# A change to a kernel

A Trainium2 kernel in Tile. Each change is traced through the code before it is run; then its result is given, and at the end why.

## The inputs

From the reference program:

~~~python
kernel_name = 'mk_gnn_ffn_d1_gnn_r8_6b59af'
~~~

The reference program's inputs, by name, type and shape:

~~~text
x: float32 [1250, 512]
src: int32 [20000]
dst: int32 [20000]
L0_gnn_Wq: float32 [512, 2048]
L0_gnn_bq: float32 [2048]
L0_gnn_Wk: float32 [512, 2048]
L0_gnn_bk: float32 [2048]
L0_gnn_Wv: float32 [512, 2048]
L0_gnn_bv: float32 [2048]
L0_gnn_Wskip: float32 [512, 2048]
L0_gnn_bskip: float32 [2048]
L0_gnn_Wlin: float32 [2048, 512]
L0_gnn_blin: float32 [512]
L0_gnn_gamma: float32 [512]
L0_gnn_beta: float32 [512]
L0_ffn_and_w1: float32 [160, 160]
L0_ffn_and_b1: float32 [160]
L0_ffn_and_w2: float32 [160, 160]
L0_ffn_and_b2: float32 [160]
L0_ffn_or_w1: float32 [160, 160]
L0_ffn_or_b1: float32 [160]
L0_ffn_or_w2: float32 [160, 160]
L0_ffn_or_b2: float32 [160]
L0_ffn_xor_w1: float32 [160, 160]
L0_ffn_xor_b1: float32 [160]
L0_ffn_xor_w2: float32 [160, 160]
L0_ffn_xor_b2: float32 [160]
~~~

## The kernel

This version passes the check below. Parts that the changes do not touch are left out, as marked.

~~~python
from contextlib import ExitStack
import concourse.bass as bass
import concourse.tile as tile
from concourse import mybir
from concourse._compat import with_exitstack
F = mybir.dt.float32
R = mybir.dt.float32r
H = mybir.dt.float16
B = mybir.dt.bfloat16
I = mybir.dt.int32
AF = mybir.ActivationFunctionType
OP = mybir.AluOpType
AX = mybir.AxisListType
N, D, NH, HC, E = 1250, 512, 4, 2048, 20000
KC = D // 128
TN = 125
NT = N // TN
GD = 8
EW = 128
NB = E // EW
NC, CN, CG = 4, 313, 44
NG = NC * CG
NQ = NG // 4
NS = NG * GD
NU = NS // 128
PAIRS = [(0,)] + [(t, t + 1) for t in range(1, NU, 2)]
EPS = 1e-5
BIG = 1e30
ROUND = float(1.5 * 2 ** 23)
def rows(ap, offset, pattern):
    return bass.AP(tensor=ap.tensor, offset=ap.offset + offset, ap=pattern)
@with_exitstack
def graph_ffn(ctx, tc, x, src, dst, WqT, WkT, WvT, WskT, Wlin, bias4, blin,
# ... lines 34 to 36 left out
    const = ctx.enter_context(tc.tile_pool(name="const", bufs=1))
    dram = ctx.enter_context(tc.tile_pool(name="dram", bufs=1, space=bass.MemoryType.DRAM))
    PS = bass.MemoryType.PSUM
    def copy_act(o, i, **k):
        act.activation(o, i, AF.Identity, **k)
    def mm3(o, lh, ll, rh, rl, first, last):
        pe.matmul(o, lh, rh, start=first, stop=False)
        pe.matmul(o, lh, rl, start=False, stop=False)
        pe.matmul(o, ll, rh, start=False, stop=last)
    table = dram.tile([N, 2 * D], H, name="table")
    dstp = dram.tile([NB + 2, EW], I, name="dstp")
    srcp = dram.tile([NB + 2, EW], I, name="srcp")
    pd = dram.tile([10, 128], F, name="pd")
    bnd = dram.tile([2, 256], F, name="bnd")
    reld = dram.tile([2, 128, EW], H, name="reld")
    psp = ctx.enter_context(ExitStack())
    ps = psp.enter_context(tc.tile_pool(name="ps", bufs=1, space=PS))
    m16 = ctx.enter_context(tc.tile_pool(name="m16", bufs=1, side="right"))
    mhi = m16.tile([128, KC, NH + 1, D], H, name="mhi")
    mlo = m16.tile([128, KC, NH + 1, D], H, name="mlo")
    warm = mlo[:, 0, 0, :]
    dve.memset(warm, 0.0)
    pw = ps.tile([128, D], F, name="b6")
    for k in range(8):
        pe.matmul(pw, warm[:, :128], warm, start=True, stop=True)
    idxT = const.tile([128, 256], I, name="idxT")
    jp = idxT[:, :128]
    pool.iota(jp, pattern=[[1, 128]], base=0, channel_multiplier=-1)
    identf = const.tile([128, 128], F, name="identf")
    dve.tensor_scalar(identf, jp, 0.0, None, op0=OP.is_equal)
    identh = const.tile([128, 128], H, name="identh")
    dve.tensor_scalar(identh, jp, 0.0, None, op0=OP.is_equal)
    pid = const.tile([128, 1], I, name="pid")
    pool.iota(pid, pattern=[[1, 1]], base=0, channel_multiplier=1)
    t8 = const.tile([128, 2], I, name="t8")
    dve.tensor_scalar(t8[:, 0:1], pid, 2, 7, op0=OP.logical_shift_right, op1=OP.bitwise_and)
    dve.tensor_scalar(t8[:, 1:2], pid, 3, None, op0=OP.bitwise_and)
    drow = const.tile([128, 1], F, name="drow")
    dve.tensor_copy(drow, t8[:, 0:1])
    hcol = const.tile([128, 1], F, name="hcol")
    dve.tensor_copy(hcol, t8[:, 1:2])
    h4 = const.tile([128, NH], F, name="h4")
    pool.iota(h4, pattern=[[1, NH]], base=0, channel_multiplier=0, allow_small_or_imprecise_dtypes=True)
    hmask = const.tile([128, NH], F, name="hmask")
    dve.tensor_scalar(hmask, h4, hcol, None, op0=OP.is_equal)
    s32 = const.tile([128, 4], I, name="s32")
    dve.tensor_scalar(s32[:, 0:1], pid, 31, None, op0=OP.bitwise_and)
    dve.tensor_scalar(s32[:, 1:2], pid, 5, None, op0=OP.logical_shift_right)
    s32f = const.tile([128, 2], F, name="s32f")
    dve.tensor_copy(s32f, s32[:, :2])
    selq = const.tile([128, 128], F, name="selq")
    pool.iota(selq, pattern=[[1, 32], [0, NH]], base=0, channel_multiplier=0, allow_small_or_imprecise_dtypes=True)
    dve.tensor_scalar(selq, selq, s32f[:, 0:1], None, op0=OP.is_equal)
    blk = const.tile([128, 4], F, name="blk")
    dve.tensor_scalar(blk, h4, s32f[:, 1:2], None, op0=OP.is_equal)
    zer = const.tile([128, 16], F, name="zer")
    dve.memset(zer, 0.0)
    g8 = const.tile([128, 2], F, name="g8")
    pool.iota(g8, pattern=[[128 * GD, 2]], base=0, channel_multiplier=GD, allow_small_or_imprecise_dtypes=True)
    d8 = const.tile([128, GD], F, name="d8")
    pool.iota(d8, pattern=[[1, GD]], base=0, channel_multiplier=0, allow_small_or_imprecise_dtypes=True)
    nthr = const.tile([128, 10], F, name="nthr")
    pool.iota(nthr, pattern=[[128, 10]], base=0, channel_multiplier=1, allow_small_or_imprecise_dtypes=True)
    w16 = const.tile([128, 4, 16], F, name="w16")
    pool.iota(w16, pattern=[[0, 4], [1, 16]], base=-16, channel_multiplier=0, allow_small_or_imprecise_dtypes=True)
    i16 = const.tile([128, 16], F, name="i16")
    pool.iota(i16, pattern=[[1, 16]], base=0, channel_multiplier=0, allow_small_or_imprecise_dtypes=True)
    gam = const.tile([128, D], F, name="gam")
    bet = const.tile([128, D], F, name="bet")
    w2b = const.tile([128, 480], F, name="w2b")
    b2b = const.tile([128, 2, 3], F, name="b2b")
    w18 = const.tile([18, 480], R, name="w18")
    bvW = const.tile([128, D], F, name="bvW")
    c0b = const.tile([128, D], F, name="c0b")
    slot = const.tile([128, 3, 16], F, name="slot")
    sloti = const.tile([128, 2, 16], I, name="sloti")
    seen = const.tile([1, 1], I, name="seen")
    sbT = const.tile([128, 4, NU], F, name="sbT")
    nrm = const.tile([128, NH, 2, 3], F, name="nrm")
    nrv = const.tile([128, 3, NH, 2], F, name="nrv")
    scA = const.tile([128, 2, NH], F, name="scA")
    scM = const.tile([128, 2, NH + 1], F, name="scM")
    scB = const.tile([128, 4, NH], F, name="scB")
    scR = const.tile([128, 3], F, name="scR")
    scO = const.tile([128, 2], F, name="scO")
    scZ = const.tile([128, NH], F, name="scZ")
    ubs = const.tile([128, KC, NH], F, name="ubs")
    bqk = const.tile([128, NH], F, name="bqk")
    XN = {c: const.tile([128, 2 * KC, 256], H, name=f"xn{c}") for c in range(2)}
    XV = {}
    a16p = ctx.enter_context(ExitStack())
    a16 = a16p.enter_context(tc.tile_pool(name="a16", bufs=1, side="right"))
    ahi = a16.tile([128, KC, NH, D], H, name="ahi")
    alo = a16.tile([128, KC, NH, D], H, name="alo")
    wb16 = a16.tile([128, KC, 2, NH], H, name="wb16")
    stg = ctx.enter_context(ExitStack())
    st = stg.enter_context(tc.tile_pool(name="st", bufs=4, side="left"))
    s1p = stg.enter_context(ExitStack())
    s1 = s1p.enter_context(tc.tile_pool(name="s1", bufs=1, side="left"))
    ones = st.tile([128, 128], F, name="ones", bufs=1)
    dve.memset(ones, 1.0)
    def bank(k, shape, dt=F):
        return ps.tile(shape, dt, name=f"b{k}" if k < 7 else "misc")
    squares = []
    nraw = [0]
    def raw_tile():
        nraw[0] += 1
        k = nraw[0] % 5
        if k < 2:
            return XN[k].bitcast(F).rearrange("p a (b c) -> p (a b) c", c=128).rearrange("p (t k) c -> p t (k c)", t=2)
        return st.tile([128, 2, D], F, name="raw", bufs=3)
    def load_pair(w, r0, side, sq, bias=(), diag=None):
# ... lines 149 to 154 left out
        hi = st.tile([128, 2, D], R, name=side + "hi")
        lo = st.tile([128, 2, D], R, name=side + "lo")
# ... lines 157 to 159 left out
        for b in bias:
            bias_sum(b[0], raw, *b[1:])
        return hi, lo
    def square():
        while squares:
            raw, sq = squares.pop(0)
            jk = st.tile([128, 2 * D], B, name="jk", bufs=1)
            act.activation(jk, raw.rearrange("p t d -> p (t d)"), AF.Square, accum_out=sq)
    bqs = st.tile([128, NH, KC, 16], R, name="bqs", bufs=1)
    bks = st.tile([128, NH, KC, 16], R, name="bks", bufs=1)
    blr = st.tile([1, D], F, name="blr", bufs=1)
    pool.dma_start(blr, blin)
    brow = s1.tile([64, 128], F, name="pk")
    pool.dma_start(brow, bias4)
    last = s1.tile([1, NB], I, name="last")
    pool.dma_start(last, rows(dst, EW - 1, [[E, 1], [EW, NB]]))
    NPAD = (NB + 2) * EW - E
    pool.dma_start(dstp.rearrange("(o a) b -> o (a b)", o=1)[:, :E], dst.rearrange("(o a) -> o a", o=1))
    pool.dma_start(srcp.rearrange("(o a) b -> o (a b)", o=1)[:, :E], src.rearrange("(o a) -> o a", o=1))
    padi = s1.tile([1, 2, 2 * EW], I, name="cur")
    pool.memset(padi[:, 0], 2000)
    pool.memset(padi[:, 1], 0)
    for k, e in enumerate((dstp, srcp)):
        pool.dma_start(e.rearrange("(o a) b -> o (a b)", o=1)[:, E:], padi[:, k, :NPAD])
    pcol = bank(7, [128, 64])
    pe.transpose(pcol, brow, identf[:64, :64])
    colf = s1.tile([128, 4, NH, KC], F, name="colf")
    dve.tensor_copy(colf.rearrange("p a b c -> p (a b c)"), pcol)
    zb = s1.tile([128, NH * KC * 16], F, name="oth")
    dve.memset(zb, 0.0)
    for v, tl in ((0, bqs), (1, bks)):
        dve.tensor_copy(tl.rearrange("p a b c -> p (a b c)"), zb)
        for h in range(NH):
            r = 8 * v + 2 * h
            dve.tensor_copy(tl[:, h, :, r], colf[:, v, h, :])
            dve.tensor_sub(tl[:, h, :, r + 1], colf[:, v, h, :], tl.bitcast(F)[:, h, :, r])
    def bias_sum(acc, raw, v, h, c):
        for t in range(2):
            b = colf[:, v, h, c + t:c + t + 1]
            if h == c == t == 0:
                dve.tensor_scalar(acc, raw[:, t], b, None, op0=OP.mult)
            else:
                dve.scalar_tensor_tensor(acc, raw[:, t], b, acc, op0=OP.mult, op1=OP.add)
    bsq = s1.tile([128, 3, NH, KC], F, name="bsq")
    dve.tensor_mul(bsq[:, :2], colf[:, :2], colf[:, :2])
    dve.tensor_scalar(bsq[:, 0], bsq[:, 0], 1.0 / D, None, op0=OP.mult)
    dve.tensor_scalar(bsq[:, 1], bsq[:, 1], 1.0 / 64, None, op0=OP.mult)
    dve.tensor_reduce(nrm[:, :, :, 2].rearrange("p h k -> p k h"), bsq[:, :2], axis=AX.X, op=OP.add)
    dve.tensor_mul(bsq[:, 2], colf[:, 0], colf[:, 1])
    bqc = s1.tile([128, NH], F, name="bqc")
    dve.tensor_reduce(bqc, bsq[:, 2], axis=AX.X, op=OP.add)
    def bound(dst, k, a, b):
        t = s1.tile([128, 4], F, name="bnd", bufs=2)
        ti = t.bitcast(I)
        dve.tensor_mul(t[:, 0:1], a, b)
        dve.tensor_scalar(t[:, 0:1], t[:, 0:1], 1e-30, 1e30, op0=OP.max, op1=OP.min)
        dve.tensor_scalar(ti[:, 1:2], ti[:, 0:1], 23, None, op0=OP.logical_shift_right)
        dve.tensor_scalar(ti[:, 1:2], ti[:, 1:2], 129.0, None, op0=OP.add)
        di = dst.bitcast(I)
        dve.tensor_scalar(di[:, 1, k:k + 1], ti[:, 1:2], 1, 23, op0=OP.logical_shift_right,
                          op1=OP.logical_shift_left)
        dve.tensor_scalar(di[:, 0, k:k + 1], di[:, 1, k:k + 1], -1.0, float((254 + 15) << 23), op0=OP.mult,
                          op1=OP.add)
    def sums(src_, n, k=7):
        p = bank(k, [128, n])
        pe.matmul(p, ones, src_, start=True, stop=True)
        return p
    def newton(v, y, a):
        dve.tensor_scalar(y.bitcast(I), v.bitcast(I), -0.5, float(0x5F3759DF), op0=OP.mult, op1=OP.add)
        c = 1.0
        for _ in range(3):
            if v.shape[-1] == 1:
                dve.scalar_tensor_tensor(a, y, v, y, op0=OP.mult, op1=OP.mult)
            else:
                dve.tensor_mul(a, y, y)
                dve.tensor_mul(a, a, v)
            dve.scalar_tensor_tensor(y, a, 3.0 * c * c, y, op0=OP.subtract, op1=OP.mult)
            c *= -2.0 * c * c
        return 1.0 / c
    def norm_in():
        XS = {}
        def load(b):
            if b < NT // 2:
                XS[b] = s1.tile([TN, 2, D], F, name="xs", bufs=2)
                pool.dma_start(XS[b], x[2 * b * TN:2 * (b + 1) * TN, :].rearrange("(t p) d -> p t d", p=TN))
# ... lines 245 to 247 left out
        for b in range(NT // 2):
            mv = s1.tile([TN, 2, 2], F, name="mv", bufs=2)
            nr = s1.tile([TN, 3, 2], F, name="nr", bufs=2)
            xs = XS.pop(b)
            for k in range(2):
                bs = s1.tile([TN, 6], F, name="bs", bufs=2)
# ... lines 254 to 261 left out
            pk = s1.tile([TN, 2, 2, D], H, name="pk")
# ... lines 263 to 269 left out
    def plan():
        g16 = s1.tile([128, 128], F, name="g16")
        pool.iota(g16, pattern=[[1, 16], [0, GD]], base=0, channel_multiplier=0, allow_small_or_imprecise_dtypes=True)
        gq = s1.tile([128, 3], I, name="gq")
        dve.tensor_scalar(gq[:, 0:1], pid, 15, None, op0=OP.bitwise_and)
        dve.tensor_scalar(gq[:, 1:2], pid, 4, None, op0=OP.logical_shift_right)
        dve.tensor_scalar(gq[:, 2:3], pid, 7, None, op0=OP.bitwise_and)
        gf = s1.tile([128, 3], F, name="gf")
        dve.tensor_copy(gf, gq)
        dve.tensor_scalar(g16, g16, gf[:, 0:1], None, op0=OP.is_equal)
        gm = s1.tile([128, 8], F, name="gm")
        dve.tensor_scalar(gm, d8, gf[:, 1:2], None, op0=OP.is_equal)
        ck = s1.tile([NC * GD, 8], F, name="ck")
        cki = s1.tile([NC * GD, 2], I, name="cki")
        dve.tensor_scalar(cki[:, 0:1], pid[:NC * GD, :], 3, None, op0=OP.logical_shift_right)
        dve.tensor_scalar(cki[:, 1:2], pid[:NC * GD, :], 7, None, op0=OP.bitwise_and)
        dve.tensor_copy(ck[:, 0:2], cki)
        dve.tensor_scalar(ck[:, 2:3], ck[:, 0:1], float(-CN), float(N), op0=OP.mult, op1=OP.add)
        dve.tensor_scalar(ck[:, 2:3], ck[:, 2:3], float(CN), -1.0, op0=OP.min, op1=OP.add)
        dve.tensor_sub(ck[:, 2:3], ck[:, 2:3], ck[:, 1:2])
        dve.tensor_scalar(ck[:, 4:8], h4[:NC * GD, :], ck[:, 0:1], None, op0=OP.is_equal)
        cn = s1.tile([NC, 1], F, name="cn")
        dve.tensor_scalar(cn, pid[:NC, :], float(CN), None, op0=OP.mult)
        dm = s1.tile([128, GD], F, name="dm")
        dve.tensor_scalar(dm, d8, gf[:, 2:3], None, op0=OP.is_equal)
        lastf = s1.tile([1, NB], F, name="junk")
        dve.tensor_copy(lastf, last)
        pb = bank(6, [128, NB])
        pe.matmul(pb, ones[:1, :], lastf, start=True, stop=True)
        lb = s1.tile([128, NB], H, name="lb")
        copy_act(lb, pb)
        junk = s1.tile([128, NB], F, name="junk")
        yield
        def count(o, e, thr):
            w = e.shape[-1]
            dve.scalar_tensor_tensor(junk[:, :w], e, thr, one_w[:, :w], op0=OP.is_lt, op1=OP.mult, accum_out=o)
        one_w = s1.tile([128, NB], B, name="one_w")
        dve.memset(one_w, 1.0)
        pc = s1.tile([128, 2, 10], F, name="pc")
# ... lines 309 to 312 left out
        pi = s1.tile([128, 10], I, name="pi")
        dve.tensor_copy(pi, pc[:, 0])
        pw = s1.tile([128, 10, EW], I, name="wi")
        for t in range(10):
            pool.indirect_dma_start(out=pw[:, t, :], out_offset=None, in_=dstp,
                                    in_offset=bass.IndirectOffsetOnAxis(ap=pi[:, t:t + 1], axis=0))
        for _ in range(4):
            yield
        for t in range(10):
            count(pc[:, 1, t:t + 1], pw[:, t, :], nthr[:, t:t + 1])
            if t % 5 == 4:
                yield
        dve.scalar_tensor_tensor(pc[:, 1], pc[:, 0], float(EW), pc[:, 1], op0=OP.mult, op1=OP.add)
        sp.dma_start(pd.rearrange("t p -> p t"), pc[:, 1])
        w = CN + 1
        pn = s1.tile([NC * GD, 5, w], F, name="wi")
        io, nx = pn[:NC, 2], pn[:NC, 3]
        pool.dma_start(pn[:, 0, :], rows(pd, 0, [[CN, NC], [0, GD], [1, w]]))
        pool.dma_start(pn[:, 1, :], rows(pd, 1, [[CN, NC], [1, GD], [1, w]]))
        pool.iota(pn[:, 2, :], pattern=[[1, w]], base=0, channel_multiplier=0, allow_small_or_imprecise_dtypes=True)
        pool.tensor_scalar(pn[:, 4, :], pn[:, 2, :], ck[:, 2:3], 1e6, op0=OP.is_gt, op1=OP.mult)
        for _ in range(3):
            yield
        dve.tensor_add(pn[:, 1, :], pn[:, 1, :], pn[:, 4, :])
        dve.scalar_tensor_tensor(pn[:, 4, :], pn[:, 1, :], float(EW), pn[:, 0, :], op0=OP.subtract, op1=OP.is_le)
        pt = bank(6, [NC, w])
        pe.matmul(pt, ck[:, 4:8], pn[:, 4, :], start=True, stop=True)
        dve.tensor_add(nx, pt, io)
        yield
        for k in range(2):
            pool.dma_start(bnd[k].rearrange("(a b) -> a b", b=16), zer[:16, :16])
        cu = s1.tile([NC, CG + 1], F, name="cu")
        dve.memset(cu[:, 0:1], 0.0)
        for k in range(CG):
            a, b = min(k, CN), min(GD * k, CN) + 1
            dve.scalar_tensor_tensor(pn[:NC, 4, a:b], io[:, a:b], cu[:, k:k + 1], nx[:, a:b], op0=OP.is_equal,
                                     op1=OP.mult, accum_out=cu[:, k + 1:k + 2])
            if k % 4 == 3:
                yield
        bn = s1.tile([NC, 2, CG], F, name="bn")
        dve.tensor_sub(bn[:, 1, :], cu[:, 1:], cu[:, :CG])
        dve.tensor_scalar(bn[:, 0, :], cu[:, :CG], cn, None, op0=OP.add)
        for k in range(2):
            sp.dma_start(bnd[k, :NG].rearrange("(c s) -> c s", s=CG), bn[:, k, :])
        bc = s1.tile([128, 2, 2], F, name="bc")
        sp.dma_start(bc, rows(bnd, 0, [[1, 128], [256, 2], [128, 2]]))
        for _ in range(4):
            yield
        bi = s1.tile([128, 2], I, name="bi")
        dve.tensor_copy(bi, bc[:, 0, :])
        wp = s1.tile([128, 2], F, name="wp")
        for g in range(2):
            pool.indirect_dma_start(out=wp[:, g:g + 1], out_offset=None, in_=rows(pd, 0, [[1, 1280], [1, 1]]),
                                    in_offset=bass.IndirectOffsetOnAxis(ap=bi[:, g:g + 1], axis=0))
        for _ in range(4):
            yield
        ci = s1.tile([128, 2], I, name="ci")
        dve.tensor_copy(ci, wp)
        wi = s1.tile([128, 2, 2, EW], I, name="wi")
        for a, tb in enumerate((dstp, srcp)):
            for g in range(2):
                pool.indirect_dma_start(out=wi[:, g, a, :], out_offset=None, in_=tb,
                                        in_offset=bass.IndirectOffsetOnAxis(ap=ci[:, g:g + 1], axis=1))
        for _ in range(4):
            yield
        rel = s1.tile([128, 2, EW], H, name="rel")
# ... lines 379 to 381 left out
        ge = s1.tile([128, 2, EW], H, name="ge")
        dve.tensor_scalar(ge, rel, 0.0, None, op0=OP.is_ge)
        cs = s1.tile([128, 2], F, name="cs")
        for g in range(2):
            dve.scalar_tensor_tensor(junk[:, :EW], rel[:, g, :], bc[:, 1, g:g + 1], ge[:, g, :], op0=OP.is_lt,
                                     op1=OP.mult, accum_out=cs[:, g:g + 1])
        pt = sums(cs, 2, 6)
        fl = s1.tile([128, 1], F, name="fl")
        dve.tensor_reduce(fl, pt, axis=AX.X, op=OP.add)
        dve.tensor_scalar(fl, fl, float(E), None, op0=OP.is_equal)
        yield
        dve.tensor_copy(seen, fl[:1, :])
        dve.tensor_sub(bc[:, 0, :], bc[:, 0, :], g8)
        dve.scalar_tensor_tensor(bc[:, 0, :], bc[:, 0, :], fl, g8, op0=OP.mult, op1=OP.add)
        dve.tensor_scalar(bc[:, 1, :], bc[:, 1, :], float(GD), fl, op0=OP.subtract, op1=OP.mult)
        dve.tensor_scalar(bc[:, 1, :], bc[:, 1, :], float(GD), None, op0=OP.add)
        v8 = s1.tile([128, GD], F, name="v8", bufs=2)
        sl = s1.tile([128, 2, 2, GD], F, name="sl")
        for g in range(2):
            dve.tensor_scalar(sl[:, g, 0], d8, bc[:, 0, g:g + 1], None, op0=OP.add)
            dve.tensor_scalar(sl[:, g, 1], sl[:, g, 0], float(N), None, op0=OP.is_lt)
            dve.scalar_tensor_tensor(v8, d8, bc[:, 1, g:g + 1], sl[:, g, 1], op0=OP.is_lt, op1=OP.mult)
            dve.tensor_mul(sl[:, g, 0], sl[:, g, 0], v8)
# ... lines 405 to 407 left out
        def to_slots(v, n, k0):
            mv = s1.tile([128, 2, n, 8, GD], F, name=f"mv{n}")
            for g in range(2):
                dve.tensor_tensor(mv[:, g], v[:, g, :, None, :].to_broadcast([128, n, 8, GD]),
                                  gm[:, None, :, None].to_broadcast([128, n, 8, GD]), op=OP.mult)
            p = bank(6, [128, 2, n, 8, GD])
            for g in range(2):
                pe.matmul(p[:, g].rearrange("p k t d -> p (k t d)"), g16, mv[:, g].rearrange("p k t d -> p (k t d)"),
                          start=True, stop=True)
            for g in range(2):
                dve.tensor_tensor(mv[:, g], p[:, g], dm[:, None, None, :].to_broadcast([128, n, 8, GD]), op=OP.mult)
                dve.tensor_reduce(slot[:, k0:k0 + n, 8 * g:8 * g + 8], mv[:, g], axis=AX.X, op=OP.add)
        to_slots(sl, 2, 0)
        dve.tensor_copy(sloti, slot[:, :2, :])
        yield
        srch = s1.tile([128, 2, EW], H, name="srch")
        copy_act(srch, wi[:, :, 1, :])
        pt = bank(6, [128, 2, 128], H)
        for g in range(2):
            pe.transpose(pt[:, g, :], srch[:, g, :], identh)
        copy_act(idxT, pt.rearrange("p a b -> p (a b)"))
        yield
        ct = s1.tile([128, 2, 1, GD], F, name="ct")
        for g in range(2):
            for d in range(GD):
                dve.scalar_tensor_tensor(junk[:, :EW], rel[:, g, :], float(d), one_w[:, :EW], op0=OP.is_equal,
                                         op1=OP.mult, accum_out=ct[:, g, 0, d:d + 1])
            yield
        dve.tensor_scalar(ct, ct, 1.0, None, op0=OP.min)
        to_slots(ct, 1, 2)
        yield
    def ffn_weights():
        w1r = s1.tile([18, 480], F, name="pk")
# ... lines 441 to 451 left out
        hi = s1.tile([18, 480], R, name="xs", bufs=2)
        dve.tensor_copy(hi, w1r)
        lo = s1.tile([18, 480], F, name="xs", bufs=2)
        dve.tensor_sub(lo, w1r, hi.bitcast(F))
        pm = s1.tile([18, 3], F, name="pm")
# ... lines 457 to 465 left out
    def scales_a(pub):
        rw = st.tile([16, D], F, name="raw", bufs=3)
        copy_act(rw, pub)
        pt = bank(7, [128, KC, 16])
        for i in range(KC):
            pe.transpose(pt[:, i, :], rw[:, i * 128:(i + 1) * 128], identf[:16, :16])
        b = s1.tile([128, 2, KC, NH], F, name="bcol")
        for k in range(2):
            dve.tensor_reduce(b[:, k], pt[:, :, 8 * k:8 * k + 8].rearrange("p i (h l) -> p i h l", l=2), axis=AX.X, op=OP.add)
        for k, c in enumerate((2.0 ** -5, 2.0 ** -3, 8.0)):
            dve.tensor_scalar(scB[:, k], scA[:, 0], c, None, op0=OP.mult)
        dve.tensor_scalar(scB[:, 3], scA[:, 1], 2.0 ** -18 / float(D) ** 0.5, None, op0=OP.mult)
        def each(k):
            return scB[:, None, k].to_broadcast([128, KC, NH])
        dve.tensor_mul(ubs, b[:, 0], each(0))
        dve.tensor_mul(b[:, 1], b[:, 1], each(1))
        dve.tensor_copy(wb16[:, :, 0, :], b[:, 1])
        dve.tensor_sub(wb16[:, :, 1, :], b[:, 1], wb16[:, :, 0, :])
        t = s1.tile([128, NH], F, name="hm")
        dve.tensor_mul(t, scB[:, 3], hmask)
        dve.tensor_reduce(scR[:, 0:1], t, axis=AX.X, op=OP.add)
        dve.tensor_scalar(scR[:, 1:2], scR[:, 0:1], -1.0, None, op0=OP.mult)
        pq = sums(bqc, NH)
        dve.tensor_mul(bqk, pq, scB[:, 2])
    def chain(*gs):
        for g in gs:
            yield from g
    plan_work = chain(plan())
    norm_work = chain(norm_in(), ffn_weights())
    def advance(g, n=1):
        for _ in range(n):
            next(g, None)
    def evac(hi, lo, p, s):
        copy_act(hi, p, scale=s)
        dve.scalar_tensor_tensor(lo, p, s, hi, op0=OP.mult, op1=OP.subtract)
    LP, MV, MW, MS = {}, {}, {}, {}
    def load_a(u):
        h, c2 = divmod(u, 2)
        r0 = h * D + c2 * 256
        LP[u] = (load_pair(WqT, r0, "L", nrm[:, h, 0, c2:c2 + 1]), load_pair(WkT, r0, "R", nrm[:, h, 1, c2:c2 + 1]))
    def load_first():
        raw = [raw_tile() for _ in range(2)]
        pr = [[st.tile([128, 2, D], R, name=side + k) for k in ("hi", "lo")] for side in "LR"]
        for t in range(2):
            for r, (hi, lo), w in zip(raw, pr, (WqT, WkT)):
                sp.dma_start(r[:, t], w[128 * t:128 * t + 128, :])
                copy_act(hi[:, t], r[:, t])
                dve.tensor_sub(lo[:, t], r[:, t], hi[:, t].bitcast(F))
        for k in range(2):
            squares.append((raw[k], nrm[:, 0, k, 0:1]))
        LP[0] = pr
    def load_v(h, c2):
        r0 = h * D + c2 * 256
        MV[h, c2] = load_pair(WvT, r0, "L", nrv[:, 0, h, c2:c2 + 1])
        MW[h, c2] = load_pair(Wlin, r0, "R", nrv[:, 1, h, c2:c2 + 1],
                              [(bvW, 2, h, 2 * c2), (c0b, 3, h, 2 * c2)], 2 * c2 if h == 0 else None)
    def load_s(h, c2):
        MS[h, c2] = load_pair(WskT, h * D + c2 * 256, "L", nrv[:, 2, h, c2:c2 + 1])
    load_first()
    load_a(1)
    square()
    pub = bank(5, [16, D])
    nb = 0
    for h in range(NH):
        pa = [bank((nb + i) % 5, [128, D]) for i in range(KC)]
        nb += KC
        for c2 in range(2):
            u = 2 * h + c2
            if u + 2 < 2 * NH:
                load_a(u + 2)
            else:
                load_v(0, u + 2 - 2 * NH)
            if u >= 2 * NH - 2:
                square()
            (qh, ql), (kh, kl) = LP.pop(u)
            for c in range(2):
                cc = 2 * c2 + c
                f, e = (h == 0 and cc == 0), (h == NH - 1 and cc == KC - 1)
                if cc == KC - 1:
                  with tc.high_priority(offset=150):
                    p = sums(nrm[:, h].rearrange("p a b -> p (a b)"), 6)
                    n2 = s1.tile([128, 2], F, name="n2", bufs=2)
                    dve.tensor_reduce(n2, p.rearrange("p (a b) -> p a b", b=3), axis=AX.X, op=OP.add)
                    bound(scA, h, n2[:, 0:1], n2[:, 1:2])
                for i in range(KC):
                    s = slice(i * 128, (i + 1) * 128)
                    mm3(pa[i], qh[:, c, s], ql[:, c, s], kh[:, c], kl[:, c], cc == 0, cc == KC - 1)
                pe.matmul(pub, bqs[:, h, cc, :], kh[:, c], start=f, stop=False)
                pe.matmul(pub, bqs[:, h, cc, :], kl[:, c], start=False, stop=False)
                pe.matmul(pub, bks[:, h, cc, :], qh[:, c], start=False, stop=False)
                pe.matmul(pub, bks[:, h, cc, :], ql[:, c], start=False, stop=e)
                if cc == KC - 1:
                  with tc.high_priority(offset=150):
                    for i in range(KC):
                        evac(ahi[:, i, h, :], alo[:, i, h, :], pa[i], scA[:, 0, h:h + 1])
                if c == 1:
                    square()
                advance(norm_work)
                advance(plan_work, 4)
    advance(norm_work)
    scales_a(pub)
    psk = [bank(2 + i, [128, D]) for i in range(KC)]
    nb = 0
    for h in range(NH):
        pairs = [MV.pop((h, k)) for k in range(2)], [MW.pop((h, k)) for k in range(2)]
        V = [(a[:, c], b[:, c]) for a, b in pairs[0] for c in range(2)]
        W = [(a[:, c], b[:, c]) for a, b in pairs[1] for c in range(2)]
        for i in range(KC):
            if i % 2 == 0:
                load_s(h, i // 2)
            if i == 3:
                square()
            s = slice(i * 128, (i + 1) * 128)
            if i == 0:
              with tc.high_priority(offset=150):
                pn = bank((0, 1, 7)[nb % 3], [128, 2, 2])
                nb += 1
                for k in range(2):
                    pe.matmul(pn[:, k], ones, nrv[:, k, h, :], start=True, stop=True)
                n2 = s1.tile([128, 2], F, name="n2", bufs=2)
                dve.tensor_reduce(n2, pn, axis=AX.X, op=OP.add)
                bound(scM, h, n2[:, 0:1], n2[:, 1:2])
            p = bank((0, 1, 7)[nb % 3], [128, D])
            nb += 1
            for c in range(KC):
                mm3(p, V[c][0][:, s], V[c][1][:, s], W[c][0], W[c][1], c == 0, c == KC - 1)
            with tc.high_priority(offset=150):
                evac(mhi[:, i, h, :], mlo[:, i, h, :], p, scM[:, 0, h:h + 1])
            advance(norm_work)
            advance(plan_work, 4)
        for c2 in range(2):
# ... lines 597 to 600 left out
            for c in range(2):
                cc = 2 * c2 + c
                f, e = (h == 0 and cc == 0), (h == NH - 1 and cc == KC - 1)
                for i in range(KC):
                    s = slice(i * 128, (i + 1) * 128)
                    mm3(psk[i], sh[:, c, s], sl[:, c, s], W[cc][0], W[cc][1], f, e)
                advance(plan_work, 4)
    advance(norm_work, 1000)
    advance(plan_work, 1000)
    pn = bank((0, 1, 7)[nb % 3], [128, 2, 2 * NH])
    nb += 1
    for k in range(2):
        pe.matmul(pn[:, k], ones, nrv[:, 1 + k].rearrange("p h b -> p (h b)"), start=True, stop=True)
    n2 = s1.tile([128, 2], F, name="n2", bufs=2)
    dve.tensor_reduce(n2, pn, axis=AX.X, op=OP.add)
    bound(scM, NH, n2[:, 0:1], n2[:, 1:2])
    bm = s1.tile([128, 4], F, name="bm")
    dve.tensor_reduce(bm[:, 0:1], scM[:, 1], axis=AX.X, op=OP.max)
    dve.tensor_reduce(bm[:, 1:2], scM[:, 0], axis=AX.X, op=OP.min)
    dve.tensor_copy(scO[:, 0:1], bm[:, 1:2])
    dve.tensor_scalar(scO[:, 1:2], bm[:, 0:1], 2.0 ** -23, None, op0=OP.mult)
    zz = s1.tile([128, NH], F, name="hm")
    dve.tensor_scalar(zz, scM[:, 0, :NH], bm[:, 0:1], 2.0 ** -3, op0=OP.mult, op1=OP.mult)
    dve.tensor_mul(zz, zz, hmask)
    dve.tensor_reduce(scR[:, 2:3], zz, axis=AX.X, op=OP.add)
    dve.tensor_scalar(scZ, scM[:, 1, :NH], bm[:, 1:2], 2.0 ** -27, op0=OP.mult, op1=OP.mult)
    dve.tensor_scalar(gam, gam, -1.0 / 8192, None, op0=OP.mult)
    s1p.close()
    def load_xn(T, xg):
        pool.indirect_dma_start(out=xg, out_offset=None, in_=table,
                                in_offset=bass.IndirectOffsetOnAxis(ap=sloti[:, 0, T:T + 1], axis=0))
        sp.dma_start_transpose(XV[T], xg)
    def views(c):
        for k, T in enumerate(PAIRS[c]):
            XV[T] = XN[c][:, :, 128 * k:128 * k + 128]
    for c in range(2):
        xg = st.tile([128, 2, 2 * D], H, name="raw", bufs=3)
        views(c)
        for k, T in enumerate(PAIRS[c]):
            load_xn(T, xg[:, k])
    for i in range(KC):
        evac(mhi[:, i, NH, :], mlo[:, i, NH, :], psk[i], scO[:, 0:1])
    pool.tensor_add(c0b[:1], c0b[:1], blr)
    for k, o in enumerate((bvW, c0b)):
        p = bank(6 + k, [128, D])
        pe.matmul(p, ones, o, start=True, stop=True)
        copy_act(o, p)
    stg.close()
    gp = ExitStack()
    gs = gp.enter_context(tc.tile_pool(name="gs", bufs=2, side="left"))
    UT, X, XT, SP_, MK, PP, RDN, PT, ZS, ZT, FP = ({} for _ in range(11))
    def qbk(nt, xv):
        p = bank(7, [128, 2, 8])
        for k in range(nt):
            n = slice(128 * k, 128 * k + 128)
# ... lines 656 to 661 left out
        sb = gs.tile([128, 2, 2, NH], F, name="sb", bufs=1)
        copy_act(sb[:, :nt].rearrange("p k a h -> p k (a h)"), p[:, :nt], scale=0.25)
        dve.tensor_add(sb[:, :nt, 0], sb[:, :nt, 0], sb[:, :nt, 1])
        dve.tensor_add(sb[:, :nt, 0], sb[:, :nt, 0], bqk[:, None, :].to_broadcast([128, nt, NH]))
        return sb[:, :nt, 0]
    def u_block(j, h, nt, xv, ut, nb):
        nn = 128 * nt
        p = bank((0, 1, 7)[nb % 3], [128, 256])
        js = slice(j * 128, (j + 1) * 128)
        for i in range(KC):
            mm3(p[:, :nn], ahi[:, i, h, js], alo[:, i, h, js], xv[:, i, :nn], xv[:, KC + i, :nn], i == 0, i == KC - 1)
        tm = gs.tile([128, 256], F, name="tm")
        tv, pv = (a[:, :nn].rearrange("p (t n) -> p t n", n=128) for a in (tm, p))
        kw = dict(scale=2.0 ** -13, bias=ubs[:, j, h:h + 1])
        copy_act(tv, pv, **kw)
        copy_act(ut[:, :nt, j, 0, :, h], pv, **kw)
        dve.tensor_sub(ut[:, :nt, j, 1, :, h], tv, ut[:, :nt, j, 0, :, h])
    def u_work(c):
        t0, nt = PAIRS[c][0], len(PAIRS[c])
        ut = gs.tile([128, 2, KC, 2, 128, NH], H, name="ut")
        for k in range(nt):
            UT[t0 + k] = ut[:, k]
        xv = XN[c]
        for j in range(KC):
            for h in range(NH):
                u_block(j, h, nt, xv, ut, j * NH + h)
                if (j, h) == (1, 0):
                    sb1 = qbk(nt, xv)
                    sbk = gs.tile([128, 4, 2, NH], F, name="sbk", bufs=1)
                    for k in range(nt):
                        dve.tensor_tensor(sbk[:, :, k], sb1[:, None, k].to_broadcast([128, 4, NH]),
                                          blk[:, :, None].to_broadcast([128, 4, NH]), op=OP.mult)
                    p = bank(7, [128, 4, 2, NH])
                    for k in range(nt):
                        pe.matmul(p[:, :, k], selq, sbk[:, :, k], start=True, stop=True)
                    for k in range(nt):
                        dve.tensor_mul(sbk[:, :, k], p[:, :, k], hmask[:, None, :].to_broadcast([128, 4, NH]))
                    dve.tensor_reduce(sbT[:, :, t0:t0 + nt], sbk[:, :, :nt], axis=AX.X, op=OP.add)
                yield
    def gather(q):
        for k in range(4):
            g = 4 * q + k
            X[g] = gs.tile([128, 2 * D], H, name="xe", bufs=14)
            pool.indirect_dma_start(out=X[g], out_offset=None, in_=table,
                                    in_offset=bass.IndirectOffsetOnAxis(ap=idxT[:, g:g + 1], axis=0))
    def xpose(q):
        for k in range(4):
            g = 4 * q + k
            XT[g] = gs.tile([128, 2 * KC, 128], H, name="xt", bufs=6)
            if q >= 40 and k == 3:
                p = bank(g % 2, [128, 2 * KC, 128], H)
                for i in range(2 * KC):
                    pe.transpose(p[:, i], X[g][:, 128 * i:128 * i + 128], identh)
                dve.tensor_copy(XT[g], p)
            else:
                sp.dma_start_transpose(XT[g], X[g])
    def masks(q):
        mk = gs.tile([128, 4, EW], B, name="mk")
        mr = mk.bitcast(H)
        for k in range(4):
            sp.dma_start(mr[:, k, :], rows(reld, 4 * (q + k) * EW, [[EW, 4], [0, 32], [1, EW]]))
        dve.tensor_scalar(mk, mr, drow, -BIG, op0=OP.not_equal, op1=OP.mult)
        for k in range(4):
            MK[q + k] = mk[:, k, :]
    def scores(q):
        p = bank(2 + q % 2, [128, 3, EW])
        SP_[q] = p
        xv = [XT[4 * q + k].rearrange("p (l c) e -> p c l e", l=2) for k in range(4)]
        t, ql = divmod(q, 4)
        def u(k, j, l):
            return UT[t][:, j, l, 32 * ql + GD * k:32 * ql + GD * k + GD, :].rearrange("p n h -> p (n h)")
        def both(j, stop):
            for k in range(4):
                pe.matmul(p[32 * k:32 * k + 32, :2, :], u(k, j, 0), xv[k][:, j], start=(j == 0), stop=stop,
                          skip_group_check=True)
        def high(j):
            for k in range(4):
                pe.matmul(p[32 * k:32 * k + 32, 0, :], u(k, j, 1), xv[k][:, j, 0, :], start=False,
                          stop=False, skip_group_check=True)
# ... lines 741 to 747 left out
    def softmax(q):
        p = SP_[q]
        t1 = gs.tile([128, EW], F, name="t1", bufs=1)
        dve.scalar_tensor_tensor(t1, p[:, 0, :], sbT[:, q % 4, q // 4:q // 4 + 1], MK.pop(q), op0=OP.add, op1=OP.add)
        c = gs.tile([128, 4], F, name="c4", bufs=4)
        dve.tensor_tensor_reduce(t1, p[:, 1, :], t1, scale=1.0, scalar=-3e38, op0=OP.add, op1=OP.max,
                                 accum_out=c[:, 0:1])
        dve.tensor_scalar(c[:, 1:2], c[:, 0:1], -BIG / 10, scR[:, 1:2], op0=OP.max, op1=OP.mult)
        PP[q] = gs.tile([128, EW], F, name="pp")
        act.activation(PP[q], t1, AF.Exp, scale=scR[:, 0:1], bias=c[:, 1:2], accum_out=c[:, 2:3])
        dve.tensor_scalar(c[:, 2:3], c[:, 2:3], 0.5, scR[:, 2:3], op0=OP.max, op1=OP.mult)
        dve.reciprocal(c[:, 3:4], c[:, 2:3])
        RDN[q] = c[:, 3:4]
    def ptrans(q):
        p = SP_.pop(q)[:, 2, :]
        pe.transpose(p, PP.pop(q), identf)
        th = gs.tile([128, 128], H, name="th")
        tl = gs.tile([128, 128], H, name="tl")
        copy_act(th, p, scale=4096.0)
        dve.scalar_tensor_tensor(tl, p, 4096.0, th, op0=OP.mult, op1=OP.subtract)
        PT[q] = (th, tl)
    def zsum(q):
        th, tl = PT.pop(q)
        p = bank(4, [128, D])
        xv = [X.pop(4 * q + k) for k in range(4)]
        for s, (w, l) in enumerate(((th, 0), (th, 1), (tl, 0))):
            for k in range(4):
                pe.matmul(p[32 * k:32 * k + 32], w[:, 32 * k:32 * k + 32], xv[k][:, D * l:D * l + D],
                          start=(s == 0), stop=(s == 2), skip_group_check=True)
        ZS[q] = gs.tile([128, D], F, name="zs")
        copy_act(ZS[q], p, scale=RDN.pop(q))
    def ztrans(q):
        p = bank(5, [128, KC, 128])
        zs = ZS.pop(q)
        for i in range(KC):
            pe.transpose(p[:, i, :], zs[:, i * 128:(i + 1) * 128], identf)
        t, ql = divmod(q, 4)
        if ql == 0:
            ZT[t] = (gs.tile([128, KC, 4, 128], H, name="zh"), gs.tile([128, KC, 4, 128], H, name="zl"))
        zh, zl = ZT[t]
        copy_act(zh[:, :, ql, :], p)
        dve.tensor_sub(zl[:, :, ql, :], p, zh[:, :, ql, :])
    def tail_mm(t):
        p = bank(0 if t == NU - 1 else 6, [128, D])
        wide = None
        if t in (NU - 2, NU - 1):
            if t == NU - 2:
                FP["end"] = gs.tile([128, 2, 3, D], F, name="ut")
# ... lines 796 to 809 left out
    def norm_col(hx):
        bs = gs.tile([128, 6], F, name="bs2")
        mv = gs.tile([128, 4], F, name="mv2")
        dve.bn_stats(bs, hx)
        dve.bn_aggr(mv[:, :2], bs)
        dve.tensor_scalar(mv[:, 1:2], mv[:, 1:2], EPS, None, op0=OP.add)
        return mv[:, 0:1], mv[:, 2:3], newton(mv[:, 1:2], mv[:, 2:3], mv[:, 3:4])
    def first_part(t, wide):
        if wide is None:
            xt, ha, xd = (gs.tile([128, D], F, name=n, bufs=1) for n in ("xin", "ha", "xd"))
        else:
            xt, ha, xd = (wide[:, k, :] for k in range(3))
        pool.indirect_dma_start(out=xt, out_offset=None, in_=x,
                                in_offset=bass.IndirectOffsetOnAxis(ap=sloti[:, 0, t:t + 1], axis=0))
        dve.scalar_tensor_tensor(ha, bvW, slot[:, 2, t:t + 1], c0b, op0=OP.mult, op1=OP.add)
        pool.tensor_add(xt, xt, bet)
        FP[t] = xt, ha, xd
    def tail_rest(t, p, wide):
# ... lines 828 to 842 left out
        bt = gs.tile([128, 4, 16], F, name="bt", bufs=1)
        dve.scalar_tensor_tensor(bt, xd[:, 16:80].rearrange("p (a b) -> p a b", b=16), 0.5, w16, op0=OP.is_gt,
                                 op1=OP.mult)
        fi = gs.tile([128, 4, 4], F, name="fi")
        dve.tensor_reduce(fi[:, 0, :], bt, axis=AX.X, op=OP.min)
        dve.tensor_scalar(fi[:, 1, :], fi[:, 0, :], 0.0, 16.0, op0=OP.is_lt, op1=OP.mult)
        in6 = gs.tile([128, 2, 6], F, name="in6")
# ... lines 850 to 854 left out
        inp = gs.tile([128, 2, 3, 6], R, name="inp")
        dve.tensor_copy(inp[:, :, 0:2, :], in6[:, :, None, :].to_broadcast([128, 2, 2, 6]))
        dve.tensor_sub(inp[:, :, 2, :], in6, inp.bitcast(F)[:, :, 0, :])
        yield
        pi = bank(7, [18, 2, 128])
        inf = inp.bitcast(F).rearrange("p r a b -> p r (a b)")
        for r in range(2):
            pe.transpose(pi[:, r, :], inf[:, r, :], identf)
        inT = gs.tile([18, 2, 128], R, name="inT", bufs=1)
        copy_act(inT, pi)
        yield
        y = gs.tile([128, 2, 3], F, name="y")
        scr = gs.tile([128, 160], F, name="scr", bufs=1)
        for r in range(2):
            pf = bank(7 if t < NU - 1 or r else 1, [128, 480])
            pe.matmul(pf, inT[:, r, :], w18, start=True, stop=True)
            for o in range(3):
                dve.scalar_tensor_tensor(scr, pf[:, 160 * o:160 * o + 160], 0.0, w2b[:, 160 * o:160 * o + 160],
                                         op0=OP.max, op1=OP.mult, accum_out=y[:, r, o:o + 1])
            yield
        dve.tensor_add(y, y, b2b)
        w = gs.tile([128, 8], F, name="w8")
        dve.tensor_scalar(w[:, 0:3], xd[:, 1:4], 0.5, None, op0=OP.is_gt)
        dve.tensor_reduce(w[:, 6:7], w[:, 0:3], axis=AX.X, op=OP.max)
        dve.tensor_scalar(w[:, 4:5], w[:, 0:1], -1.0, 1.0, op0=OP.mult, op1=OP.add)
        dve.tensor_mul(w[:, 1:2], w[:, 1:2], w[:, 4:5])
# ... lines 881 to 884 left out
        rs_ = gs.tile([128, 2], F, name="res")
        dve.tensor_reduce(rs_, y, axis=AX.X, op=OP.add)
# ... lines 887 to 889 left out
        oh = gs.tile([128, 2, 16], F, name="oh")
# ... lines 891 to 898 left out
    def step(q):
        while q:
            try:
                next(q[0])
                return
            except StopIteration:
                q.pop(0)
    def fill(k, r=0):
        for _ in range(k):
            step(tails)
        for _ in range(r):
            step(rests)
    XN[2] = gs.tile([128, 2 * KC, 256], H, name="xn2", bufs=1)
    def load_pair_xn(c):
        if c > 2:
            XN[c] = XN[c - 3]
        views(c)
        for T in PAIRS[c]:
            load_xn(T, gs.tile([128, 2 * D], H, name="xe", bufs=14))
# ... lines 918 to 962 left out
    with tc.If(found == 0):
        with ExitStack() as fb:
            gs = fb.enter_context(tc.tile_pool(name="fs", bufs=1, side="left"))
            CW = (NB + 2) * EW // 128
            ei = gs.tile([128, 2, CW], I, name="ei")
            for k, e in enumerate((dstp, srcp)):
                sp.dma_start(ei[:, k, :], e.rearrange("a b -> (a b)").rearrange("(p c) -> p c", p=128))
            ef = gs.tile([128, 2, CW], F, name="ef")
            dve.tensor_copy(ef, ei)
            io = gs.tile([128, 1280], F, name="io")
            pool.iota(io, pattern=[[1, 1280]], base=0, channel_multiplier=0, allow_small_or_imprecise_dtypes=True)
            xa = gs.tile([TN, NT, 2 * D], H, name="xa")
# ... lines 975 to 977 left out
            xf = gs.tile([128, 2 * KC, 1280], H, name="xf")
            for t in range(10):
                xg = gs.tile([128, 2 * D], H, name="xg")
# ... lines 981 to 983 left out
            for t in range((N + 127) // 128):
                XV[t] = xf[:, :, t * 128:(t + 1) * 128]
                sbn = qbk(1, xf[:, :, t * 128:(t + 1) * 128])
                ut = gs.tile([128, 1, KC, 2, 128, NH], H, name="ut")
# ... lines 988 to 992 left out
                for c in range(CW):
                    os = gs.tile([128, N], B, name="os", bufs=2)
                    dve.tensor_scalar(os, io[:, :N], ef[:, 1, c:c + 1], None, op0=OP.is_equal)
                    od = gs.tile([128, 128], B, name="od", bufs=2)
# ... lines 997 to 999 left out
                cn = gs.tile([128, N], F, name="cn")
                for k, (a, w) in enumerate(cols):
                    copy_act(cn[:, a:a + w], pn[k][:, :w])
                mk = gs.tile([128, N], F, name="mk")
# ... lines 1004 to 1006 left out
                zh = gs.tile([128, KC, 4, 128], H, name="zh")
                zl = gs.tile([128, KC, 4, 128], H, name="zl")
                ZT[t] = (zh, zl)
                for h in range(NH):
                    s_ = gs.tile([128, N], F, name="s_")
# ... lines 1012 to 1018 left out
                    c = gs.tile([128, 4], F, name="c4")
# ... lines 1020 to 1029 left out
                    for k in range(NT):
                        p = bank(7, [TN, 128])
                        pe.transpose(p, s_[:, k * TN:(k + 1) * TN], identf)
                        th = gs.tile([TN, 128], H, name="th", bufs=2)
                        tl = gs.tile([TN, 128], H, name="tl", bufs=2)
# ... lines 1035 to 1037 left out
                    zs = gs.tile([128, D], F, name="zs")
# ... lines 1039 to 1048 left out
_OUTS = [((N, D), 'float32')]
def kernel(**inputs):
# ... lines 1051 to 1071 left out
    for name, a in feeds.items():
        a = _np.ascontiguousarray(a)
        arrays[f"in_{name}_dram"] = a
        args.append(nc.dram_tensor(f"in_{name}_dram", a.shape, _mybir.dt.from_np(a.dtype), kind="ExternalInput").ap())
    for i, (shape, dtype) in enumerate(_OUTS):
        args.append(nc.dram_tensor(f"out_{i}_dram", shape, _mybir.dt.from_np(_np.dtype(dtype)), kind="ExternalOutput").ap())
# ... lines 1078 to 1082 left out
~~~

## The check

Each version is built for the chip and then run in the instruction-level simulator with its race detector on. The run must end, and the outputs must be finite and agree with the reference within bounds. A version can fail by a data race, a semaphore race, a deadlock, NaN or inf, wrong values, a read of memory that it has not written, or a refusal by the build. The simulator fills memory that was never written with NaN and refuses most reads of bytes that still belong to an earlier tile. Tile gives a tile its slot at its first write; tiles of one tag take their slots in the order in which the code first writes them, while other ready work may be reordered; a deadlock over slots is found when the kernel is built. The race detector takes semaphore waits and drains, with what follows from them, as order. Queue order serves between TensorE's matmuls and transposes, except in the row-tile case below; on another engine it does not order a compute instruction's write after an earlier compute instruction's read, whatever the distance. It also counts as data races, when nothing orders them, two engines on one PSUM bank and 32-partition quadrant, reads included; two matmuls from different row tiles of one tiling mode into one bank and quadrant; and two Pool instructions in which different Q7 cores both read or both write the same 16 partitions, the cores being counted from each operand's start partition. A wait on an engine's compute instruction covers its earlier compute instructions. Most reads of SBUF or PSUM bytes last written under another tensor's name are refused, padding included.

## Change 1, to the kernel above

~~~diff
--- before.py
+++ after.py
@@ -181,7 +181,7 @@
     pool.memset(padi[:, 1], 0)
     for k, e in enumerate((dstp, srcp)):
         pool.dma_start(e.rearrange("(o a) b -> o (a b)", o=1)[:, E:], padi[:, k, :NPAD])
-    pcol = bank(7, [128, 64])
+    pcol = bank(6, [128, 64])
     pe.transpose(pcol, brow, identf[:64, :64])
     colf = s1.tile([128, 4, NH, KC], F, name="colf")
     dve.tensor_copy(colf.rearrange("p a b c -> p (a b c)"), pcol)
@@ -524,10 +524,10 @@
     load_first()
     load_a(1)
     square()
-    pub = bank(5, [16, D])
+    pub = bank(7, [16, D])
     nb = 0
     for h in range(NH):
-        pa = [bank((nb + i) % 5, [128, D]) for i in range(KC)]
+        pa = [bank((nb + i) % 6, [128, D]) for i in range(KC)]
         nb += KC
         for c2 in range(2):
             u = 2 * h + c2
~~~

### Trace

1. The diff, hunk by hunk.
 - Hunk 1: `pcol` [128, 64] F moves from `bank(7)`, tag "misc", to `bank(6)`, tag "b6".
 - Hunk 2a: `pub` [16, D] F moves from tag "b5" to tag "misc".
 - Hunk 2b: `pa` rotates over tags b0 to b5 instead of b0 to b4.
 - No shapes, SBUF tiles or instructions change. The pool `ps` has `bufs=1`, so each tag has one slot.

2. PSUM space. The tags are b0 to b6 and "misc", eight banks. b5 already holds [128, KC, 128] F in `ztrans`, 2 KiB per partition, and "misc" already holds [128, D] F. No tag grows.

3. `pcol` in b6. The earlier tile of that tag is the warm-up `pw`, released after its eight matmuls. `pcol` is written whole by `pe.transpose(pcol, brow, identf[:64, :64])` and read by `dve.tensor_copy(colf..., pcol)`. The next b6 tile is `pb` in `plan`, which waits for that copy. The copy depends only on the `brow` DMA and `identf`, so the slot comes free.

4. The rotation of `pa`, with nb = 0, 4, 8, 12:
 - h=0: banks 0, 1, 2, 3.
 - h=1: banks 4, 5, 0, 1.
 - h=2: banks 2, 3, 4, 5.
 - h=3: banks 0, 1, 2, 3.
 The four banks of one head are distinct. A reused bank waits for `evac` of an earlier head, which needs `scA[:, 0, h:h + 1]`. With `pub` gone from b5, no other tile claims b5 in this loop, and `psk` later takes b2 to b5 after the last evacuations. The rotation alone adds no conflict.

5. The life of `pub`. Its first write is `pe.matmul(pub, bqs[:, h, cc, :], kh[:, c], start=f, stop=False)` at h=0, cc=0. It accumulates on every one of the 16 (h, cc) trips, and `stop=e` comes at h=3, cc=3. Its reader is `copy_act(rw, pub)` in `scales_a(pub)`, after the loop. The single "misc" slot is therefore held from h=0, cc=0 until after the loop.

6. Does another tile need "misc" inside that window? At cc == KC - 1 the loop runs `p = sums(nrm[:, h].rearrange("p a b -> p (a b)"), 6)`. The signature is `def sums(src_, n, k=7)`, so the 6 is the width n, k stays 7, and `bank(7, [128, 6])` has tag "misc". The call `sums(cs, 2, 6)` in `plan` does pass k=6 and is unaffected. So four more "misc" tiles are written in the loop, the first at h=0, cc=3. The code writes `pub` first (cc=0), so this `p` is second in its tag and must wait for the release of `pub`. `tc.high_priority` does not alter the first-write order within a tag.

7. What the release of `pub` needs, followed backwards:
 - `copy_act(rw, pub)` needs all `pub` matmuls through h=3, cc=3, which need the pairs `LP[6]` and `LP[7]`.
 - Those pairs come from `load_pair` tiles "Lhi", "Llo", "Rhi", "Rlo" in pool `st` with `bufs=4`. Units 0 to 3 take the four slots, and units 4 to 7 wait for the release of units 0 to 3.
 - Units 0 and 1 (h=0) are read by `mm3(pa[i], ...)` into b0 to b3. These banks are free, so both units release and units 4 and 5 can load.
 - Units 2 and 3 (h=1) are read by `mm3` into banks 4, 5, 0, 1. The tiles in b0 and b1 wait for the release of the h=0 tiles.
 - That release needs `evac(ahi[:, i, 0, :], alo[:, i, 0, :], pa[i], scA[:, 0, 0:1])`.
 - `scA[:, 0, 0:1]` is written by `bound(scA, h, n2[:, 0:1], n2[:, 1:2])`, `n2` by `dve.tensor_reduce(n2, p...)`, and `p` by the matmul in `sums`, which waits for "misc".

8. The cycle is closed: `pub` release, then units 6 and 7 loaded, then units 2 and 3 released, then b0 and b1 free, then h=0 evacuated, then `scA`, then `p`, then `pub` release. These are data and slot dependencies, so no reordering of ready work breaks them, even if the `pub` matmuls are moved ahead of the `mm3` calls. The middle lines of `load_pair` are left out; the two tile calls that fix the four slots are printed. The deadlock is certain.

9. Remaining places. In `scales_a`, `pt = bank(7, [128, KC, 16])` follows `copy_act(rw, pub)`, which does not depend on `pt`, so that handover would be sound. The accumulation flags of `pub` are unchanged, and Tile never lets two live tiles share the slot, so the `start=True` of `sums` cannot clear the written-bits of `pub` mid-group. Lines of `norm_in` and `ffn_weights` are left out; any "misc" use there could only add waiters.

10. Weighing. Steps 2 to 4 close without a fault, and no space or operand rule is touched. The only fault is the slot cycle of steps 6 to 8, present on every schedule. It should be reported as a deadlock over the "misc" slot when the kernel is built, before any simulation could show a race or wrong values.

Verdict before the run: it deadlocks (chance of passing: 3 in 100).

### Result

The version deadlocked.

~~~text
DeadlockException: Deadlock detected!
Tile misc_447 (needed by I-448, InstMatmult from kernel.py::225) is waiting for a slot of tag 'misc' (without tag= or offset=, a tile's tag is its name) of pool 'ps' (bufs=1); all of that tag's slots are held by misc_246.
Tile b0_513 (needed by I-532, InstMatmult from kernel.py::43) is waiting for a slot of tag 'b0' (without tag= or offset=, a tile's tag is its name) of pool 'ps' (bufs=1); all of that tag's slots are held by b0_247.
Tile b1_514 (needed by I-535, InstMatmult from kernel.py::43) is waiting for a slot of tag 'b1' (without tag= or offset=, a tile's tag is its name) of pool 'ps' (bufs=1); all of that tag's slots are held by b1_248.
Tile Lhi_719 (needed by I-721, InstActivation from kernel.py::41) is waiting for a slot of tag 'Lhi' (without tag= or offset=, a tile's tag is its name) of pool 'st' (bufs=4); all of that tag's slots are held by Lhi_252, Lhi_394, Lhi_517, Lhi_619.
Tile b2_713 (needed by I-729, InstMatmult from kernel.py::43) is waiting for a slot of tag 'b2' (without tag= or offset=, a tile's tag is its name) of pool 'ps' (bufs=1); all of that tag's slots are held by b2_249.
Tile b3_714 (needed by I-732, InstMatmult from kernel.py::43) is waiting for a slot of tag 'b3' (without tag= or offset=, a tile's tag is its name) of pool 'ps' (bufs=1); all of that tag's slots are held by b3_250.
Tile b4_715 (needed by I-735, InstMatmult from kernel.py::43) is waiting for a slot of tag 'b4' (without tag= or offset=, a tile's tag is its name) of pool 'ps' (bufs=1); all of that tag's slots are held by b4_511.
Tile b5_716 (needed by I-738, InstMatmult from kernel.py::43) is waiting for a slot of tag 'b5' (without tag= or offset=, a tile's tag is its name) of pool 'ps' (bufs=1); all of that tag's slots are held by b5_512.
[cut]
~~~

## Trying a fix

Steps 6 to 8 found this. `misc_246` is `pub`, and `misc_447` is the `sums` tile. `b0_513` and `b1_514` are the tiles of h=1, and `Lhi_719` is the "Lhi" tile of unit 6; b2 to b5 queue behind; the rest is cut. The four `sums` tiles need another short-lived tag, and only b6 offers one.

~~~diff
--- before.py
+++ after.py
@@ -544,5 +544,5 @@
                 if cc == KC - 1:
                   with tc.high_priority(offset=150):
-                    p = sums(nrm[:, h].rearrange("p a b -> p (a b)"), 6)
+                    p = sums(nrm[:, h].rearrange("p a b -> p (a b)"), 6, 6)
                     n2 = s1.tile([128, 2], F, name="n2", bufs=2)
                     dve.tensor_reduce(n2, p.rearrange("p (a b) -> p a b", b=3), axis=AX.X, op=OP.add)
~~~

With k=6 the sums no longer wait for `pub`, so `scA` and the evacuations of h=0 can proceed. In b6 they alternate with the tiles of `plan`, each printed one read soon after its matmuls and none needing `pub` or an evacuation. Neither PSUM space nor written-bits change. The left-out lines of `ffn_weights` and `norm_in` may use "misc" or b6, but a waiter there closes a cycle only if `pub` or the sums depend on it, which is unlikely. Chance of passing: 89 in 100.

The patched version passed the check.

The run confirms that the tile of `sums` was the fault in "misc" and shows no second one behind it; the patched version was not run on a chip. The patch cures the fault and keeps all of the change, though no hunk was tested alone. The four sums now share b6 with the tiles of `plan`, so a sum and a tile of `plan` can no longer be live at once. `pq = sums(bqc, NH)` needs no mending. The forecast guessed at left-out lines.

## Why change 1 failed

The deciding rule is in the message: a tile waits while all slots of its tag are held. In the passing kernel the same `sums` call was safe because `pub` sat in b5, so nothing held "misc" through the loop.

The build stops the failing version. Forcing both tiles into one bank (not run) would corrupt `pub`: the Trainium skill, "PSUM — Partial Sum Buffer", states that a second `first_mm` in a bank and quadrant clears the open group's bits.

On a chip. The build stops while the instructions are being ordered, so no program exists and nothing reaches a chip.

The trace in hindsight. Step 6 decided it by reading the 6 in `sums(..., 6)` as the width, with `k=7`; steps 7 and 8 closed the cycle. The message bears out the rotation of step 4 and the four "Lhi" slots of step 7, which rested on the partly left-out `load_pair`. Steps 3 and 9 rested on the left-out lines of `norm_in` and `ffn_weights`; the patched version keeps `pcol` in b6 and `pub` in "misc" and passes, so those placements hold beside the patch.

To carry over. When a long-lived tile moves to another tag, list every tile of that tag first written during its life, including those that helpers allocate through a default argument such as `k=7`. Then check whether one of them can find every slot of the tag held by tiles whose release depends on it.
